# A change to a kernel

A Trainium2 kernel in raw Bass. Each change is traced through the code before it is run; then its result is given, and at the end why.

## The inputs

The reference program's inputs, by name, type and shape:

~~~text
x: float32 [16, 100, 128]
ctx_1024: float32 [16, 1444, 128]
mask_Bx1xSxS2_bf0: bool [16, 1, 100, 1444]
L0_xattn_wq_w: float32 [128, 128]
L0_xattn_wq_b: float32 [128]
L0_xattn_wk_w: float32 [128, 128]
L0_xattn_wk_b: float32 [128]
L0_xattn_wv_w: float32 [128, 128]
L0_xattn_wv_b: float32 [128]
L0_xattn_wo_w: float32 [128, 128]
L0_xattn_wo_b: float32 [128]
L0_xattn_ln_g: float32 [128]
L0_xattn_ln_b: float32 [128]
L0_ffn_router_w: float32 [128, 8]
L0_ffn_router_b: float32 [8]
L0_ffn_w1: float32 [8, 128, 1024]
L0_ffn_w2: float32 [8, 512, 128]
~~~

## The kernel

This version passes the check below. Parts that the changes do not touch are left out, as marked.

~~~python
from contextlib import ExitStack
import concourse.bass as bass
from concourse import mybir
ALU = mybir.AluOpType
# ... lines 5 to 11 stand in the diff
P = 128
LN_EPS = 1e-5
# ... lines 14 to 25 left out
def build(nc, x, params, ctx_rows, ctx_rest, mask, w1, w2, out):
    B, S, D = out.shape
    S2 = mask.shape[2]
    E, _, F2 = w1.shape
    FF = F2 // 2
    HD = D // HEADS
    assert D == P and HD == 8 and FF % P == 0 and S2 % 4 == 0
    GB = 4
    NG = B // GB
    EARLY = 2
    FULL = S2 // P
    REST = S2 - FULL * P
    CW = D + 1
    ZW = D + E
# ... lines 40 to 46 stand in the diff
    PLACES = E * CAP
    LATE_MAX = (TOKENS - P + E * (P - 1)) // P
    LATE = E + 3
# ... lines 50 to 56 stand in the diff
    out_rows = out.rearrange("b s d -> (b s) d")
    with ExitStack() as stack:
        def sb(name, shape, dtype=F32):
            return stack.enter_context(nc.sbuf_tensor(name, shape, dtype))
        def bank(name):
            return stack.enter_context(nc.psum_tensor(name, [P, 512], F32))
        def sem(name):
            return stack.enter_context(nc.semaphore(name))
        par = sb("par", [P, params.shape[1]])
        wqT, wkT, wvT, woT, wo, bk_rows, bv_rows, bo_rows, g_rows, b_rows = (par[:, n * D:(n + 1) * D] for n in range(10))
        at = 10 * D
        rw, rb_rows = par[:, at:at + E], par[:, at + E:at + 2 * E]
        bq_col, bk_col, g_col, b_col, bo_col = (par[:, at + 2 * E + n:at + 2 * E + n + 1] for n in range(5))
        ident, head_mask = sb("ident", [P, P]), sb("head_mask", [P, D])
        mean_of = sb("mean_of", [P, P])
        before, ones = sb("before", [S, S], BF16), sb("ones", [S, P], BF16)
# ... lines 73 to 76 left out
        wo_mean, woZ = sb("wo_mean", [P, 1]), sb("woZ", [P, ZW])
        bo_mean, boC = sb("bo_mean", [S, 1]), sb("boC", [S, D])
        rwC, rg, rr = sb("rwC", [P, E]), sb("rg", [P, E]), sb("rr", [P, 2 * E])
# ... lines 80 to 87 stand in the diff
        x_var, x_rstd, x_nb, x_std = (sb(n, [S, B]) for n in ("x_var", "x_rstd", "x_nb", "x_std"))
# ... lines 89 to 95 stand in the diff
        gram, s_bk, w_bv = sb("gram", [P, GB, CW]), sb("s_bk", [P, GB, D]), sb("w_bv", [P, GB, D])
        w4 = sb("w4", [P, GB])
        u_sb, m_sb = sb("u_sb", [P, GB, D]), sb("m_sb", [P, GB, D])
        ctxT = sb("ctxT", [P, GB * S])
# ... lines 100 to 102 left out
        rows = sb("rows", [S, B, ROW])
# ... lines 104 to 131 left out
        experts_f, experts_i = sb("experts_f", [P, WORDS]), sb("experts_i", [P, WORDS + 1], I32)
        first_row_i = sb("first_row_i", [P, PT], I32)
        unfilled = sb("unfilled", [P, E + PT])
# ... lines 135 to 144 stand in the diff
        bank_u, bank_m, bank_c = bank("bank_u"), bank("bank_m"), bank("bank_c")
        bank_o = [bank("bank_o0"), bank("bank_o1")]
        bank_x = bank("bank_x")
        ps_w = bank_c[:, GB * S:GB * S + GB]
        ps_mean, ps_mean_g, ps_wz = (bank_m[:, n * E:(n + 1) * E] for n in range(3))
# ... lines 150 to 167 stand in the diff
        consts_ready, wide_ready = sem("consts_ready"), sem("wide_ready")
        mean_done, rg_ready, mean_g_done = sem("mean_done"), sem("rg_ready"), sem("mean_g_done")
        rr_ready, wz_done, woZ_ready = sem("rr_ready"), sem("wz_done"), sem("woZ_ready")
        part_done, part_kept = sem("part_done"), sem("part_kept")
        gram_done, gram_kept = sem("gram_done"), sem("gram_kept")
        s_bk_ready, w_done, w4_ready, w_bv_ready = sem("s_bk_ready"), sem("w_done"), sem("w4_ready"), sem("w_bv_ready")
        u_done, u_kept, m_done, m_kept = sem("u_done"), sem("u_kept"), sem("m_done"), sem("m_kept")
        c_done, c_kept, o_done = sem("c_done"), sem("c_kept"), sem("o_done")
        res_ready, o_kept, squared = sem("res_ready"), sem("o_kept"), sem("squared")
        r_rooted, h_counted, h_rooted = sem("r_rooted"), sem("h_counted"), sem("h_rooted")
        below_ready, th_ready, e1_ready = sem("below_ready"), sem("th_ready"), sem("e1_ready")
        mask_seen_all = sem("mask_seen_all")
        choice_ready, rank_done, place_ready = sem("choice_ready"), sem("rank_done"), sem("place_ready")
        early_placed, late_placed = sem("early_placed"), sem("late_placed")
# ... lines 182 to 190 stand in the diff
        block = stack.enter_context(nc.Block())
        TILES, TILES_MAX = E + LATE, E + LATE_MAX
        def more_tiles(engine):
            engine.wait_ge(table_ready, 1)
            all_done = engine.value_load(experts_i[0:1, WORDS:WORDS + 1], min_val=0, max_val=1)
            return engine.If(all_done < 1)
        def own(h):
            return slice(h * GB, (h + 1) * GB)
        @block.sync
        def _(sp):
            def load_ctx(b):
                if b >= RING:
                    sp.wait_ge(gram_done, b - RING + 1)
                sp.dma_start(ctx_sb[:, b % RING, :], ctx_rows[b]).then_inc(ctx_in[b % RING], 16)
            def load_mask(g):
                for n in (2 * g, 2 * g + 1):
                    if n >= 2:
# ... lines 208 to 241 stand in the diff
                sp.dma_start(slots[:, t % SLOTS, :], first).then_inc(slot_in[t % SLOTS], 16)
            sp.wait_ge(early_placed, 16 * GB * EARLY)
            for e in range(E):
                load_tile(e, token_rows[e * CAP:e * CAP + P, :])
            load_mask(3)
            sp.wait_ge(late_placed, 16 * GB * (NG - EARLY))
            sp.wait_ge(first_row_ready, 1)
            def load_late(start, stop):
                for n in range(start, stop):
                    first = sp.value_load(first_row_i[0:1, n:n + 1], min_val=0, max_val=PLACES + LATE_MAX * P - P)
                    load_tile(E + n, token_rows[bass.ds(first, P), :])
            load_late(0, LATE)
            with more_tiles(sp):
                load_late(LATE, LATE_MAX)
        @block.gpsimd
        def _(pool):
            step = Steps(pool, pool_step)
            pool.memset(minus_half[:, :], -0.5).then_inc(half_set, 1)
            pool.memset(ident[:, :], 0.0).then_inc(pool_set, 1)
# ... lines 261 to 306 left out
            def place_rows(h, start=0, stop=GB):
                pool.wait_ge(place_ready, h + 1)
                if h == 0:
                    pool.wait_ge(blanked, 16)
                for b in range(h * GB + start, h * GB + stop):
                    pool.indirect_dma_start(out=token_rows[0:PLACES, :], in_=rows[:, b, :], in_offset=None,
                                            out_offset=bass.IndirectOffsetOnAxis(ap=place_i[:, b:b + 1], axis=0),
                                            bounds_check=last_place, oob_is_err=False,
                                            ).then_inc(early_placed if h < EARLY else late_placed, 16)
            def scatter(t):
                pool.wait_ge(out_ready, t + 1)
                pool.indirect_dma_start(out=out_rows[:, :], out_offset=bass.IndirectOffsetOnAxis(ap=token[:, t:t + 1], axis=0),
                                        in_=out_sb[:, t % OUTS, :], in_offset=None, bounds_check=last_token,
                                        oob_is_err=False).then_inc(out_written[t % OUTS], 16)
            def all_written(tiles):
                for n in range(OUTS):
# ... lines 323 to 334 stand in the diff
            place_rows(2, 2)
            root_h(3)
# ... lines 337 to 344 left out
            with more_tiles(pool):
                for t in range(TILES, TILES_MAX):
                    scatter(t)
                all_written(TILES_MAX)
        @block.scalar
# ... lines 350 to 360 stand in the diff
                act_.dma_start(of.rearrange("e (p k) n -> p e (k n)", p=P),
                               blank.unsqueeze(1).to_broadcast([P, E, BLANK * ROW])).then_inc(blanked, 16)
            def normalise_x(g):
                act_.wait_ge(x_nb_ready, g + 1)
                for b in range(g * GB, (g + 1) * GB):
                    last = act_.activation(xln[:, b, :], x_sb[:, b, :], ACT.Identity, bias=x_nb[:, b:b + 1],
                                           scale=x_rstd[:, b:b + 1])
                last.then_inc(xln_ready, 1)
            def keep_xT(g):
                act_.wait_ge(xlnT_done, g + 1)
                if g > 0:
                    act_.wait_ge(q_done, g)
                    act_.wait_ge(part_done, g)
                act_.activation(xlnT[:, :], bank_x[:, 0:GB * S], ACT.Copy).then_inc(xlnT_kept, 1)
            def keep_q(g):
                act_.wait_ge(q_done, g + 1)
                if g == 0:
                    act_.wait_ge(consts_ready, 1)
                act_.activation(qT[:, g * GB * S:(g + 1) * GB * S], bank_o[1][:, 0:GB * S], ACT.Identity,
                                bias=bq_dk[:, 0:1], scale=1.0 / DK).then_inc(q_kept, 1)
# ... lines 381 to 384 left out
            def keep_gram(h, pair):
                act_.wait_ge(gram_done, GB * h + 2 * pair + 2)
                if h > 0:
                    act_.wait_ge(u_done, h)
                    act_.wait_ge(w_done, h)
                act_.activation(gram[:, 2 * pair:2 * pair + 2, :],
                                bank_g[pair][:, 0:2 * CW].rearrange("p (j d) -> p j d", j=2), ACT.Copy).then_inc(gram_kept, 1)
# ... lines 392 to 409 left out
            def keep_c(h):
                act_.wait_ge(c_done, h + 1)
                if h > 0:
                    act_.wait_ge(o_done, 2 * h)
                act_.activation(ctxT[:, :], bank_c[:, 0:GB * S], ACT.Copy).then_inc(c_kept, 1)
            def squares(h):
# ... lines 416 to 418 left out
                for j in range(GB):
                    if j == 2:
                        act_.wait_ge(res_ready, 2 * h + 2)
                    last = act_.activation(square[:, j, :], res[:, j, :], ACT.Square, accum_out=sq_sum[:, j:j + 1])
                last.then_inc(squared, 1)
            def see_mask(g):
                if g > 0:
                    act_.wait_ge(mask_seen_all, GB * g)
                for b in range(g * GB, (g + 1) * GB):
                    n = b // 2
                    if b % 2 == 0:
                        act_.wait_ge(mask_in[n % 2], 16 * (n // 2 + 1))
# ... lines 431 to 439 stand in the diff
                act_.wait_ge(th_ready, h + 1)
                act_.activation(e1[:, :, :], th[:, :, :], ACT.Identity, bias=1.0, scale=-1.0).then_inc(e1_ready, 1)
            def normalise(t):
                act_.wait_ge(slot_in[t % SLOTS], 16 * (t // SLOTS + 1))
                if t >= 2:
                    act_.wait_ge(h2T_done, t - 1)
# ... lines 446 to 567 stand in the diff
            for n in range(PACK):
                step.done(v.memset(digit[:, :, n, :], float(8 ** n)))
# ... lines 570 to 576 stand in the diff
                for b in range(g * GB, (g + 1) * GB):
                    last = v.bn_aggr(x_mv[:, b, :], x_stats[:, b, :])
                last.then_inc(x_counted, 1)
            def shift_x(g):
                v.wait_ge(x_rooted, g + 1)
                v.wait_ge(x_counted, g + 1)
                v.scalar_tensor_tensor(out=x_nb[:, own(g)], in0=x_mv[:, own(g), 0], scalar=-1.0, in1=x_rstd[:, own(g)],
                                       op0=ALU.mult, op1=ALU.mult).then_inc(x_nb_ready, 1)
# ... lines 585 to 624 left out
            def prepare(g):
                v.wait_ge(xlnT_done, g + 1)
                step.then()
                step.done(v.tensor_tensor(part_a[:, own(g), :], part_a[:, own(g), :],
                                          row_consts[:, 0:E].unsqueeze(1).to_broadcast([S, GB, E]), ALU.add))
                step.done(v.tensor_tensor(xln[:, own(g), :], xln[:, own(g), :],
# ... lines 631 to 641 stand in the diff
                if h > 0:
                    v.wait_ge(m_done, h)
                v.tensor_tensor(u_sb[:, :, :], bank_u[:, :].rearrange("p (j d) -> p j d", j=GB), s_bk[:, :, :],
                                ALU.add).then_inc(u_kept, 1)
            def take_m(h):
# ... lines 647 to 654 left out
            def take_o(h):
                if h > 0:
                    v.wait_ge(squared, h)
                for half in range(2):
# ... lines 659 to 665 stand in the diff
                step.done(v.tensor_tensor(res_g[:, :, :], res[:, :, :], g_rows[0:S].unsqueeze(1).to_broadcast([S, GB, D]),
                                          ALU.mult))
            def take_x1(h):
                v.wait_ge(r_rooted, h + 1)
                step.then()
                v.wait_ge(o_kept, 2 * h + 2)
# ... lines 672 to 732 left out
            def close_first_tiles():
                step.done(v.tensor_tensor(filled[:, :], next_free[:, :], base[:, :], ALU.subtract))
                step.done(v.tensor_scalar(closed[:, :], base[:, :], float(P), None, ALU.add))
                step.then()
                step.done(v.tensor_scalar(unfilled[:, 0:E], filled[:, :], lane[:, 0:1], None, ALU.is_le))
                step.done(v.tensor_tensor(next_free[:, :], next_free[:, :], closed[:, :], ALU.max))
                step.then()
            def late_table():
# ... lines 741 to 771 left out
                v.tensor_copy(experts_i[:, 0:WORDS], experts_f[:, :]).then_inc(table_ready, 1)
                step.done(v.tensor_scalar(row_limit[:, :], tile_row[:, :], next_free[:, 0:1], None, ALU.subtract))
                step.then()
                step.done(v.scalar_tensor_tensor(out=unfilled[:, E:E + PT], in0=moved[:, :, 1], scalar=lane[:, 0:1],
                                                 in1=row_limit[:, :], op0=ALU.subtract, op1=ALU.is_le))
                step.then()
            def name_rows(t):
# ... lines 779 to 794 stand in the diff
                    v.wait_ge(out_written[t % OUTS], 16 * (t // OUTS))
                s = t % SLOTS
                v.scalar_tensor_tensor(out=out_sb[:, t % OUTS, :], in0=ps_y, scalar=slots[:, s, GATE:GATE + 1],
                                       in1=slots[:, s, 0:D], op0=ALU.mult, op1=ALU.add).then_inc(out_ready, 1)
# ... lines 799 to 879 stand in the diff
            def stay_busy(bank_, n):
                for _ in range(n):
                    pe.matmul(bank_[:, :], idle[:, 0:P], idle[:, :], start=True, stop=True)
            def gram_of(b, start=0, stop=FULL + 1):
                pair = b // 2
                to = bank_g[pair % 2][:, (b % 2) * CW:(b % 2 + 1) * CW]
                rows_of = ctx_sb[:, b % RING, :].rearrange("p (c d) -> p c d", d=CW)
                if start == 0:
                    pe.wait_ge(ctx_in[b % RING], 16 * (b // RING + 1))
                    if b >= 4 and b % 2 == 0:
                        pe.wait_ge(gram_kept, pair - 1)
# ... lines 891 to 898 stand in the diff
                pe.wait_ge(xln_ready, g + 1)
# ... lines 900 to 903 left out
                for j in range(GB):
                    last = pe.transpose(bank_x[:, j * S:(j + 1) * S], xln[:, g * GB + j, :], ident[0:S, 0:S])
                last.then_inc(xlnT_done, 1)
            def q_of(g):
                pe.wait_ge(xlnT_kept, g + 1)
                if g == 0:
                    pe.wait_ge(par_in, 16)
                else:
                    pe.wait_ge(q_kept, g)
                pe.matmul(bank_o[1][:, 0:GB * S], wqT, xlnT[:, :], start=True, stop=True).then_inc(q_done, 1)
# ... lines 914 to 926 left out
            def router_mean_g():
                pe.wait_ge(rg_ready, 1)
                pe.matmul(ps_mean_g, mean_of[:, :], rg[:, :], start=True, stop=True).then_inc(mean_g_done, 1)
# ... lines 930 to 947 left out
            def m_of(h):
                pe.wait_ge(u_kept, h + 1)
                if h > 0:
                    pe.wait_ge(m_kept, h)
                for j in range(GB):
                    last = pe.matmul(bank_m[:, j * D:(j + 1) * D], u_sb[:, j, :], wvT, start=True, stop=True)
                last.then_inc(m_done, 1)
            def c_of(h):
# ... lines 956 to 959 left out
                for j in range(GB):
                    b = h * GB + j
                    last = pe.matmul(bank_c[:, j * S:(j + 1) * S], m_sb[:, j, :], qT[:, b * S:(b + 1) * S],
                                     start=True, stop=True)
                last.then_inc(c_done, 1)
            def o_of(h):
                pe.wait_ge(c_kept, h + 1)
                if h == 0:
                    pe.wait_ge(woZ_ready, 1)
                    pe.wait_ge(q_kept, NG)
                    pe.wait_ge(part_kept, NG)
# ... lines 971 to 979 stand in the diff
                pe.wait_ge(choice_ready, h + 1)
# ... lines 981 to 989 left out
                for j in range(GB):
                    last = pe.matmul(ps_count, ones[:, :], choice[:, j, :], start=(j == 0), stop=(j == GB - 1))
# ... lines 992 to 1023 stand in the diff
                    pe.wait_ge(w2_in[t], 16)
                w2_of = w2_sb[:, bass.ds(expert, 1), :].rearrange("p o n -> p (o n)")
                for c in range(FC):
                    last = pe.matmul(ps_y, actT[:, t % 2, c * P:(c + 1) * P], w2_of[:, c * D:(c + 1) * D],
                                     start=(c == 0), stop=(c == FC - 1))
                last.then_inc(y_done, 1)
            pe.wait_ge(idle_set, 2)
# ... lines 1031 to 1116 stand in the diff
            def late(t):
                return t if t < E else (words[(t - E) // PACK] >> (3 * ((t - E) % PACK))) & 7
            experts = [late(t) for t in range(TILES_MAX)]
            def expert_of(t):
                return experts[t]
# ... lines 1122 to 1145 stand in the diff
    import numpy as np
# ... lines 1147 to 1150 left out
    x, ctx, mask, wq, bq, wk, bk, wv, bv, wo, bo, g, b, rw, rb, w1, w2 = (np.asarray(inputs[name]) for name in names)
    B, S2, D = ctx.shape
    E, FF, _ = w2.shape
    full = S2 // P
    rows = np.ones((B, P, full, D + 1), np.float32)
# ... lines 1156 to 1167 stand in the diff
    for name, a in laid.items():
        a = np.ascontiguousarray(a)
        arrays[name] = a
        args.append(nc.dram_tensor(name, a.shape, mybir.dt.from_np(a.dtype), kind="ExternalInput").ap())
# ... lines 1172 to 1174 left out
~~~

## The check

Each version is built for the chip and then run in the instruction-level simulator with its race detector on. The run must end, and the outputs must be finite and agree with the reference within bounds. A version can fail by a data race, a semaphore race, a deadlock, NaN or inf, wrong values, a read of memory that it has not written, or a refusal by the build. The simulator fills memory that was never written with NaN and refuses most reads of bytes that still belong to an earlier tile.

## Change 1, to the kernel above

~~~diff
--- before.py
+++ after.py
@@ -5,7 +5,6 @@
 ACT = mybir.ActivationFunctionType
 AX = mybir.AxisListType.X
 F32 = mybir.dt.float32
-F32R = mybir.dt.float32r
 BF16 = mybir.dt.bfloat16
 I32 = mybir.dt.int32
 U8 = mybir.dt.uint8
@@ -40,7 +39,7 @@
     TOKENS = B * S
     FC = FF // P
     MW = S2 // 4
-    RING = 5
+    RING = 8
     RSTD, NMR, GATE, TOKEN = D, D + 1, D + 2, D + 3
     ROW = D + 4
     CAP = P + (TOKENS + P - 1) // P * P
@@ -50,7 +49,7 @@
     PACK = 8
     WORDS = (LATE_MAX + PACK - 1) // PACK
     PT = WORDS * PACK
-    SLOTS, OUTS = 8, 4
+    SLOTS, OUTS = 8, 8
     BLANK = 3
     assert E <= 8 and LATE < LATE_MAX
     token_rows = nc.dram_tensor("token_rows", (PLACES + LATE_MAX * P, ROW), F32, kind="Internal").ap()
@@ -80,8 +79,7 @@
         row_consts = sb("row_consts", [S, 2 * E])
         first_w = sb("first_w", [S, GB, E])
         minus_half = sb("minus_half", [S, GB])
-        w1_raw = sb("w1_raw", [P, 2, F2])
-        w1_high, w1_low = sb("w1_high", [P, E * F2], F32R), sb("w1_low", [P, E * F2], F32R)
+        w1_sb = sb("w1_sb", [P, E, F2])
         w2_sb = sb("w2_sb", [P, E, FC * D])
         x_sb, xln = sb("x_sb", [S, B, D]), sb("xln", [S, B, D])
         x_stats, x_mv = sb("x_stats", [S, B, 6]), sb("x_mv", [S, B, 2])
@@ -89,7 +87,7 @@
         xlnT, qT = sb("xlnT", [P, GB * S]), sb("qT", [P, B * S])
         part_a, part_b = sb("part_a", [S, B, E]), sb("part_b", [S, B, E])
         ctx_sb = sb("ctx_sb", [P, RING, FULL * CW])
-        rest_sb = sb("rest_sb", [REST, B * CW])
+        rest_sb = sb("rest_sb", [P, B * CW])
         mask_sb = sb("mask_sb", [S, 2, 2 * S2], U8)
         mask_seen = sb("mask_seen", [S, GB, MW], U8)
         masked, nan_or_0 = sb("masked", [S, B]), sb("nan_or_0", [S, B], I32)
@@ -135,10 +133,9 @@
         token = sb("token", [P, E + PT], I32)
         slots = sb("slots", [P, SLOTS, ROW])
         h2 = sb("h2", [P, 2, D])
-        h2T_high, h2T_low = sb("h2T_high", [P, 2, P], F32R), sb("h2T_low", [P, 2, P], F32R)
-        space = ctx_sb[:, :, :].rearrange("p r n -> p (r n)")
-        gate_s, act, actT = (space[:, n * 2 * FF:(n + 1) * 2 * FF].rearrange("p (s f) -> p s f", s=2) for n in range(3))
-        out_sb = space[:, 6 * FF:6 * FF + OUTS * D].rearrange("p (s d) -> p s d", s=OUTS)
+        h2T = sb("h2T", [P, 2, P])
+        gate_s, actT = sb("gate_s", [P, 2, FF]), sb("actT", [P, 2, FF])
+        out_sb = sb("out_sb", [P, OUTS, D])
         unused = sb("unused", [S, 1])
         blank = slots[:, 0:BLANK, :].rearrange("p k n -> p (k n)")
         bank_g = [bank("bank_g0"), bank("bank_g1")]
@@ -150,18 +147,18 @@
         ps_rows = bank_m[0:S, 3 * E:5 * E]
         ps_part = [bank_o[0][0:S, g * GB * 2 * E:(g + 1) * GB * 2 * E] for g in range(NG)]
         ps_rank, ps_count = bank_x[0:S, 0:GB * E], bank_x[:, GB * E:GB * E + E]
-        ps_h2T, ps_y = bank_m[:, 0:P], bank_c[:, 0:D]
-        bank_actT = bank_u
-        par_in, rest_in = sem("par_in"), sem("rest_in")
-        x_in = sem("x_in")
+        last_o = [bank_u, bank_m]
+        ps_h2T, ps_y = bank_o[1][:, 0:P], bank_o[0][:, 0:D]
+        par_in = sem("par_in")
+        rest_zeroed, rest_in = sem("rest_zeroed"), [sem(f"rest_in{g}") for g in range(NG)]
+        x_in = [sem(f"x_in{g}") for g in range(NG)]
         ctx_in = [sem(f"ctx_in{s}") for s in range(RING)]
         mask_in = [sem("mask_in0"), sem("mask_in1")]
-        w1_in = [sem("w1_in0"), sem("w1_in1")]
+        w1_in = [sem(f"w1_in{e}") for e in range(E)]
         w2_in = [sem(f"w2_in{e}") for e in range(E)]
         idle_set, half_set, pool_set = sem("idle_set"), sem("half_set"), sem("pool_set")
         ident_set = sem("ident_set")
         blank_set, blanked = sem("blank_set"), sem("blanked")
-        high_kept, low_kept = sem("high_kept"), sem("low_kept")
         x_counted, x_rooted, x_nb_ready = sem("x_counted"), sem("x_rooted"), sem("x_nb_ready")
         xln_ready, xlnT_done, xlnT_kept = sem("xln_ready"), sem("xlnT_done"), sem("xlnT_kept")
         q_done, q_kept = sem("q_done"), sem("q_kept")
@@ -182,9 +179,8 @@
         first_row_ready, table_ready = sem("first_row_ready"), sem("table_ready")
         slot_in = [sem(f"slot_in{n}") for n in range(SLOTS)]
         h2_ready, h2T_done = sem("h2_ready"), sem("h2T_done")
-        h2T_high_kept, h2T_low_kept = sem("h2T_high_kept"), sem("h2T_low_kept")
+        h2T_kept = sem("h2T_kept")
         a_done, silu_done, g_done, act_ready = sem("a_done"), sem("silu_done"), sem("g_done"), sem("act_ready")
-        actT_done, actT_kept = sem("actT_done"), sem("actT_kept")
         y_done, out_ready = sem("y_done"), sem("out_ready")
         out_written = [sem(f"out_written{n}") for n in range(OUTS)]
         dve, pool_step = sem("dve_step"), sem("pool_step")
@@ -208,34 +204,48 @@
                         sp.wait_ge(mask_seen_all, 2 * (n - 1))
                     sp.dma_start(mask_sb[:, n % 2, :],
                                  mask[:, 2 * n:2 * n + 2, :].rearrange("q b k -> q (b k)")).then_inc(mask_in[n % 2], 16)
-            def load_w2(start, stop):
-                for e in range(start, stop):
-                    sp.dma_start(w2_sb[:, e, :], w2[e]).then_inc(w2_in[e], 16)
+            def load_x(g):
+                sp.dma_start(x_sb[:, own(g), :], x[g].rearrange("q (b d) -> q b d", d=D)).then_inc(x_in[g], 16)
+            def load_rest(g):
+                sp.wait_ge(rest_zeroed, g + 1)
+                sp.dma_start(rest_sb[0:REST, g * GB * CW:(g + 1) * GB * CW], ctx_rest[g]).then_inc(rest_in[g], 16)
+            def load_weights(e):
+                sp.dma_start(w1_sb[:, e, :], w1[e]).then_inc(w1_in[e], 16)
+                sp.dma_start(w2_sb[:, e, :], w2[e]).then_inc(w2_in[e], 16)
             load_ctx(0)
-            sp.dma_start(rest_sb[:, :], ctx_rest[:, :]).then_inc(rest_in, 16)
+            load_x(0)
+            load_rest(0)
             load_ctx(1)
-            for q in (slice(0, S // 16 * 16), slice(S // 16 * 16, S)):
-                sp.dma_start(x_sb[q, :, :], x[q, :, :]).then_inc(x_in, 16)
+            load_x(1)
             load_ctx(2)
             sp.dma_start(par[:, :], params[:, :]).then_inc(par_in, 16)
-            for b in range(3, 7):
+            load_ctx(3)
+            load_x(2)
+            load_x(3)
+            load_rest(1)
+            for b in range(4, RING):
                 load_ctx(b)
             load_mask(0)
-            load_ctx(7)
+            load_rest(2)
+            load_rest(3)
             load_ctx(8)
-            load_w2(0, 2)
             load_ctx(9)
+            load_ctx(10)
             load_mask(1)
-            load_ctx(10)
-            load_w2(2, 4)
+            load_weights(0)
             load_ctx(11)
+            load_weights(1)
             load_ctx(12)
-            load_w2(4, 6)
+            load_weights(2)
             load_ctx(13)
+            load_weights(3)
             load_mask(2)
             load_ctx(14)
-            load_w2(6, 8)
+            load_weights(4)
             load_ctx(15)
+            load_weights(5)
+            load_weights(6)
+            load_weights(7)
             def load_tile(t, first):
                 if t >= SLOTS:
                     sp.wait_ge(out_ready, t - SLOTS + 1)
@@ -323,12 +333,11 @@
                     pool.wait_ge(out_written[n], 16 * ((tiles - n + OUTS - 1) // OUTS))
             root_r(0)
             root_h(0)
+            place_rows(0)
             root_r(1)
-            place_rows(0)
             root_h(1)
-            place_rows(1, 0, 1)
+            place_rows(1)
             root_r(2)
-            place_rows(1, 1)
             root_h(2)
             place_rows(2, 0, 2)
             root_r(3)
@@ -350,11 +359,6 @@
         def _(act_):
             act_.wait_ge(idle_set, 2)
             act_.activation(unused[:, :], idle[0:S, 0:1], ACT.Silu)
-            def load_w1(e):
-                if e >= 2:
-                    act_.wait_ge(high_kept, e - 1)
-                    act_.wait_ge(low_kept, e - 1)
-                act_.dma_start(w1_raw[:, e % 2, :], w1[e]).then_inc(w1_in[e % 2], 16)
             def blank_tiles():
                 act_.wait_ge(blank_set, 1)
                 of = token_rows[0:PLACES].rearrange("(e c) n -> e c n", e=E)[:, 0:BLANK * P, :]
@@ -431,9 +435,6 @@
                     words = mask_sb[:, n % 2, (b % 2) * S2:(b % 2 + 1) * S2].bitcast(I32)
                     act_.activation(mask_seen[:, b % GB, :], words, ACT.Copy,
                                     accum_out=masked[:, b:b + 1]).then_inc(mask_seen_all, 1)
-            def round_high(e):
-                act_.wait_ge(w1_in[e % 2], 16 * (e // 2 + 1))
-                act_.activation(w1_high[:, e * F2:(e + 1) * F2], w1_raw[:, e % 2, :], ACT.Copy).then_inc(high_kept, 1)
             def exponents(h):
                 act_.wait_ge(below_ready, h + 1)
                 act_.activation(th[:, :, :], below[:, :, :], ACT.Tanh, scale=0.5).then_inc(th_ready, 1)
@@ -446,122 +447,92 @@
                 s = t % SLOTS
                 act_.activation(h2[:, t % 2, :], slots[:, s, 0:D], ACT.Identity, bias=slots[:, s, NMR:NMR + 1],
                                 scale=slots[:, s, RSTD:RSTD + 1]).then_inc(h2_ready, 1)
-            def keep_high(t):
+            def keep_h2T(t):
                 act_.wait_ge(h2T_done, t + 1)
                 if t >= 2:
                     act_.wait_ge(g_done, t - 1)
-                act_.activation(h2T_high[:, t % 2, :], ps_h2T, ACT.Copy).then_inc(h2T_high_kept, 1)
+                act_.activation(h2T[:, t % 2, :], ps_h2T, ACT.Copy).then_inc(h2T_kept, 1)
             def silu(t):
                 act_.wait_ge(a_done, t + 1)
                 if t >= 2:
                     act_.wait_ge(act_ready, t - 1)
                 act_.activation(gate_s[:, t % 2, :], bank_g[0][:, :], ACT.Silu).then_inc(silu_done, 1)
-            def keep_actT(t):
-                act_.wait_ge(actT_done, t + 1)
-                if t >= 2:
-                    act_.wait_ge(y_done, t - 1)
-                act_.activation(actT[:, t % 2, :], bank_actT[:, :], ACT.Copy).then_inc(actT_kept, 1)
             normalise_x(0)
-            load_w1(0)
             keep_gram(0, 0)
             normalise_x(1)
-            load_w1(1)
+            keep_xT(0)
             column_sums(0, 0)
-            keep_xT(0)
             widen()
             blank_tiles()
             keep_q(0)
-            normalise_x(2)
             keep_xT(1)
             keep_gram(0, 1)
             column_sums(0, 1)
-            round_high(0)
+            normalise_x(2)
             keep_q(1)
-            normalise_x(3)
             outer(0)
             keep_xT(2)
-            round_high(1)
+            normalise_x(3)
             keep_q(2)
+            keep_xT(3)
+            keep_c(0)
             keep_gram(1, 0)
             column_sums(1, 0)
-            keep_xT(3)
-            keep_c(0)
-            load_w1(2)
             keep_q(3)
+            squares(0)
             see_mask(0)
-            squares(0)
             keep_gram(1, 1)
             column_sums(1, 1)
-            outer(1)
-            load_w1(3)
-            round_high(2)
-            exponents(0)
-            keep_gram(2, 0)
-            column_sums(2, 0)
-            load_w1(4)
-            keep_c(1)
-            round_high(3)
-            squares(1)
-            see_mask(1)
-            keep_gram(2, 1)
-            column_sums(2, 1)
-            outer(2)
-            load_w1(5)
-            round_high(4)
-            exponents(1)
-            keep_gram(3, 0)
-            column_sums(3, 0)
-            load_w1(6)
-            keep_c(2)
-            round_high(5)
-            squares(2)
-            see_mask(2)
-            keep_gram(3, 1)
-            column_sums(3, 1)
+            for h in (1, 2):
+                outer(h)
+                exponents(h - 1)
+                keep_c(h)
+                squares(h)
+                keep_gram(h + 1, 0)
+                column_sums(h + 1, 0)
+                see_mask(h)
+                if h == NG - 2:
+                    normalise(0)
+                    keep_h2T(0)
+                    normalise(1)
+                keep_gram(h + 1, 1)
+                column_sums(h + 1, 1)
+            silu(0)
             outer(3)
-            load_w1(7)
-            round_high(6)
-            normalise(0)
+            keep_h2T(1)
             exponents(2)
-            normalise(1)
-            keep_high(0)
+            silu(1)
+            normalise(2)
             keep_c(3)
+            keep_h2T(2)
+            normalise(3)
             def tile(t, stop):
                 silu(t)
                 if t + 1 < stop:
-                    keep_high(t + 1)
-                if t == 1:
-                    squares(3)
-                if t > 0:
-                    keep_actT(t - 1)
+                    keep_h2T(t + 1)
                 if t + 2 < stop:
                     normalise(t + 2)
-            tile(0, TILES)
-            round_high(7)
-            tile(1, TILES)
+            squares(3)
+            tile(2, TILES)
             see_mask(3)
-            tile(2, TILES)
             tile(3, TILES)
             tile(4, TILES)
             exponents(3)
             for t in range(5, TILES):
                 tile(t, TILES)
-            keep_actT(TILES - 1)
             with more_tiles(act_):
                 normalise(TILES)
-                keep_high(TILES)
+                keep_h2T(TILES)
                 normalise(TILES + 1)
-                silu(TILES)
-                keep_high(TILES + 1)
-                normalise(TILES + 2)
-                for t in range(TILES + 1, TILES_MAX):
+                for t in range(TILES, TILES_MAX):
                     tile(t, TILES_MAX)
-                keep_actT(TILES_MAX - 1)
         @block.vector
         def _(v):
             step = Steps(v, dve)
             v.memset(idle[:, 0:256], 0.0).then_inc(idle_set, 1)
             v.memset(idle[:, 256:512], 0.0).then_inc(idle_set, 1)
+            for g in range(NG):
+                v.memset(rest_sb[:, g * GB * CW:(g + 1) * GB * CW], 0.0).then_inc(rest_zeroed, 1)
             v.memset(blank, 0.0).then_inc(blank_set, 1)
             for e in range(E):
                 step.done(v.memset(first_w[:, :, e], float(E - e)))
@@ -570,7 +541,7 @@
             def over(a, n=E):
                 return a.unsqueeze(2).to_broadcast([S, GB, n])
             def count_x(g):
-                v.wait_ge(x_in, 32)
+                v.wait_ge(x_in[g], 16)
                 for b in range(g * GB, (g + 1) * GB):
                     step.done(v.bn_stats(x_stats[:, b, :], x_sb[:, b, :]))
                 step.then()
@@ -631,11 +602,6 @@
                                           boC[:, :].unsqueeze(1).to_broadcast([S, GB, D]), ALU.add))
                 step.done(v.tensor_tensor(x_sb[:, own(g), :], x_sb[:, own(g), :],
                                           b_rows[0:S].unsqueeze(1).to_broadcast([S, GB, D]), ALU.add))
-            def keep_low_weights(e):
-                v.wait_ge(high_kept, e + 1)
-                of = slice(e * F2, (e + 1) * F2)
-                v.tensor_tensor(w1_low[:, of], w1_raw[:, e % 2, :], w1_high.bitcast(F32)[:, of],
-                                ALU.subtract).then_inc(low_kept, 1)
             def take_u(h):
                 v.wait_ge(u_done, h + 1)
                 v.wait_ge(s_bk_ready, 2 * (h + 1))
@@ -659,7 +625,8 @@
                     v.wait_ge(o_done, 2 * h + half + 1)
                     of = slice(2 * half, 2 * half + 2)
                     batches = slice(h * GB + 2 * half, h * GB + 2 * half + 2)
-                    rows_of = bank_o[half][0:S, 0:2 * ZW].rearrange("q (j n) -> q j n", j=2)
+                    bank_ = last_o[half] if h == NG - 1 else bank_o[half]
+                    rows_of = bank_[0:S, 0:2 * ZW].rearrange("q (j n) -> q j n", j=2)
                     v.tensor_tensor(res[:, of, :], rows_of[:, :, 0:D], xln[:, batches, :], ALU.add).then_inc(res_ready, 1)
                     v.tensor_tensor(z1[:, of, :], rows_of[:, :, D:ZW], part_b[:, batches, :], ALU.add).then_inc(o_kept, 1)
                 v.wait_ge(res_ready, 2 * h + 2)
@@ -779,16 +746,12 @@
                 v.wait_ge(slot_in[t % SLOTS], 16 * (t // SLOTS + 1))
                 step.done(v.scalar_tensor_tensor(out=token[:, t:t + 1], in0=unfilled[:, t:t + 1], scalar=SKIP,
                                                  in1=slots[:, t % SLOTS, TOKEN:TOKEN + 1], op0=ALU.mult, op1=ALU.max))
-            def keep_low(t):
-                v.wait_ge(h2T_high_kept, t + 1)
-                v.tensor_tensor(h2T_low[:, t % 2, :], ps_h2T, h2T_high.bitcast(F32)[:, t % 2, :],
-                                ALU.subtract).then_inc(h2T_low_kept, 1)
             def product(t):
                 v.wait_ge(silu_done, t + 1)
                 v.wait_ge(g_done, t + 1)
                 if t >= 2:
-                    v.wait_ge(actT_done, t - 1)
-                v.tensor_tensor(act[:, t % 2, :], gate_s[:, t % 2, :], bank_g[1][:, :], ALU.mult).then_inc(act_ready, 1)
+                    v.wait_ge(y_done, t - 1)
+                v.tensor_tensor(actT[:, t % 2, :], gate_s[:, t % 2, :], bank_g[1][:, :], ALU.mult).then_inc(act_ready, 1)
             def finish(t):
                 v.wait_ge(y_done, t + 1)
                 if t >= OUTS:
@@ -799,81 +762,64 @@
             take_parts(0)
             take_u(0)
             prepare(0)
-            keep_low_weights(0)
             take_parts(1)
+            take_m(0)
             v.wait_ge(pool_set, 15)
             step.done(v.tensor_copy(base[:, :], base_i[:, :]))
             step.done(v.tensor_copy(next_free[:, :], base_i[:, :]))
             step.done(v.tensor_copy(lane[:, :], lane_i[:, :]))
             step.done(v.tensor_copy(tile_no[:, :], tile_no_i[:, :]))
             step.done(v.tensor_copy(tile_row[:, :], tile_row_i[:, :]))
-            take_m(0)
             take_parts(2)
             prepare(1)
             take_parts(3)
             take_o(0)
-            keep_low_weights(1)
+            prepare(2)
             take_x1(0)
-            take_u(1)
-            keep_low_weights(2)
-            take_m(1)
-            choose(0)
-            place(0)
-            take_o(1)
-            prepare(2)
-            keep_low_weights(3)
-            take_x1(1)
-            take_u(2)
-            keep_low_weights(4)
-            take_m(2)
-            choose(1)
-            place(1)
-            close_first_tiles()
-            take_o(2)
             prepare(3)
-            keep_low_weights(5)
-            take_x1(2)
+            for h in (1, 2):
+                choose(h - 1)
+                take_u(h)
+                place(h - 1)
+                if h == EARLY:
+                    close_first_tiles()
+                take_m(h)
+                take_o(h)
+                take_x1(h)
+            choose(2)
             take_u(3)
+            product(0)
             take_m(3)
-            choose(2)
-            keep_low_weights(6)
+            place(2)
             name_rows(0)
-            keep_low(0)
-            place(2)
-            keep_low(1)
-            product(0)
+            product(1)
+            name_rows(1)
             take_o(3)
-            keep_low_weights(7)
-            def tile(t, stop):
-                if t + 1 < stop:
-                    keep_low(t + 1)
+            def tile(t):
                 name_rows(t)
                 product(t)
-                if t >= 2:
-                    finish(t - 2)
-            tile(1, TILES)
-            tile(2, TILES)
+                finish(t - 1)
+            finish(0)
+            name_rows(2)
+            product(2)
             take_x1(3)
-            tile(3, TILES)
+            finish(1)
+            tile(3)
             choose(3)
-            tile(4, TILES)
+            tile(4)
+            tile(5)
             place(3)
-            tile(5, TILES)
+            tile(6)
             late_table()
-            for t in range(6, TILES):
-                tile(t, TILES)
-            finish(TILES - 2)
+            for t in range(7, TILES):
+                tile(t)
             finish(TILES - 1)
             with more_tiles(v):
-                keep_low(TILES)
                 for t in range(TILES, TILES_MAX):
-                    if t + 1 < TILES_MAX:
-                        keep_low(t + 1)
                     name_rows(t)
                     product(t)
-                    if t >= TILES + 2:
-                        finish(t - 2)
-                finish(TILES_MAX - 2)
+                    if t > TILES:
+                        finish(t - 1)
                 finish(TILES_MAX - 1)
         @block.tensor
         def _(pe):
@@ -891,8 +837,8 @@
                 for c in range(start, min(stop, FULL)):
                     pe.matmul(to, rows_of[:, c, 0:D], rows_of[:, c, :], start=(c == 0), stop=False)
                 if stop > FULL:
-                    if b == 0:
-                        pe.wait_ge(rest_in, 16)
+                    if b % GB == 0:
+                        pe.wait_ge(rest_in[b // GB], 16)
                     pe.matmul(to, rest_sb[:, b * CW:b * CW + D], rest_sb[:, b * CW:(b + 1) * CW],
                               start=False, stop=True).then_inc(gram_done, 1)
             def xT_of(g):
@@ -971,9 +917,10 @@
                 else:
                     pe.wait_ge(o_kept, 2 * h)
                 for half in range(2):
+                    to = last_o[half] if h == NG - 1 else bank_o[half]
                     for j in range(2):
                         n = 2 * half + j
-                        last = pe.matmul(bank_o[half][0:S, j * ZW:(j + 1) * ZW], ctxT[:, n * S:(n + 1) * S], woZ[:, :],
+                        last = pe.matmul(to[0:S, j * ZW:(j + 1) * ZW], ctxT[:, n * S:(n + 1) * S], woZ[:, :],
                                          start=True, stop=True)
                     last.then_inc(o_done, 1)
             def ranks_of(h):
@@ -992,32 +939,28 @@
                 last.then_inc(rank_done, 1)
             def h2T_of(t):
                 pe.wait_ge(h2_ready, t + 1)
-                if t >= 1:
-                    pe.wait_ge(h2T_low_kept, t)
+                if t == 0:
+                    pe.wait_ge(o_kept, 2 * (NG - 1))
+                else:
+                    pe.wait_ge(h2T_kept, t)
                 pe.transpose(ps_h2T, h2[:, t % 2, :], ident[:, :]).then_inc(h2T_done, 1)
             def up(t, part, expert):
                 if t >= 1:
                     pe.wait_ge(*((silu_done, t) if part == 0 else (act_ready, t)))
-                elif part == 0:
-                    pe.wait_ge(gram_kept, 2 * NG)
-                if t < E:
-                    pe.wait_ge(low_kept, t + 1)
-                of = bass.ds(expert * F2 + part * FF, FF)
-                pe.wait_ge(h2T_high_kept, t + 1)
-                pe.matmul(bank_g[part][:, :], h2T_high[:, t % 2, :], w1_high[:, of], start=True, stop=False)
-                pe.matmul(bank_g[part][:, :], h2T_high[:, t % 2, :], w1_low[:, of], start=False, stop=False)
-                pe.wait_ge(h2T_low_kept, t + 1)
-                pe.matmul(bank_g[part][:, :], h2T_low[:, t % 2, :], w1_high[:, of],
-                          start=False, stop=True).then_inc((a_done, g_done)[part], 1)
-            def actT_of(t):
+                else:
+                    pe.wait_ge(gram_kept, 2 * NG - 1 + part)
+                if t < E and part == 0:
+                    pe.wait_ge(w1_in[t], 16)
+                if part == 0:
+                    pe.wait_ge(h2T_kept, t + 1)
+                w1_of = w1_sb[:, bass.ds(expert, 1), :].rearrange("p o n -> p (o n)")
+                for c in range(FC):
+                    at = part * FF + c * P
+                    last = pe.matmul(bank_g[part][:, c * P:(c + 1) * P], w1_of[:, at:at + P], h2T[:, t % 2, :],
+                                     start=True, stop=True)
+                last.then_inc((a_done, g_done)[part], 1)
+            def down(t, expert):
                 pe.wait_ge(act_ready, t + 1)
-                if t >= 1:
-                    pe.wait_ge(actT_kept, t)
-                for c in range(FC):
-                    last = pe.transpose(bank_actT[:, c * P:(c + 1) * P], act[:, t % 2, c * P:(c + 1) * P], ident[:, :])
-                last.then_inc(actT_done, 1)
-            def down(t, expert):
-                pe.wait_ge(actT_kept, t + 1)
                 if t >= 1:
                     pe.wait_ge(out_ready, t)
                 if t < E:
@@ -1031,86 +974,81 @@
             stay_busy(bank_c, 12)
             gram_of(0)
             gram_of(1)
-            gram_of(2)
+            xT_of(0)
+            gram_of(2, 0, 6)
             router_mean()
-            xT_of(0)
+            gram_of(2, 6)
+            q_of(0)
+            router_mean_g()
+            xT_of(1)
             gram_of(3, 0, 5)
-            router_mean_g()
-            gram_of(3, 5, 8)
-            q_of(0)
-            gram_of(3, 8)
             router_columns()
             part_of(0)
-            xT_of(1)
+            gram_of(3, 5)
+            q_of(1)
+            part_of(1)
             gram_of(4, 0, 5)
             u_of(0)
-            q_of(1)
-            gram_of(4, 5, 8)
-            part_of(1)
             xT_of(2)
-            gram_of(4, 8)
+            gram_of(4, 5, 9)
+            q_of(2)
+            part_of(2)
             m_of(0)
-            gram_of(5, 0, 6)
-            q_of(2)
-            gram_of(5, 6, 10)
+            gram_of(4, 9)
+            gram_of(5, 0, 3)
+            xT_of(3)
             c_of(0)
-            gram_of(5, 10)
-            part_of(2)
-            xT_of(3)
-            gram_of(6, 0, 4)
+            gram_of(5, 3, 7)
             q_of(3)
-            gram_of(6, 4, 6)
             part_of(3)
-            gram_of(6, 6)
             o_of(0)
+            gram_of(5, 7)
+            gram_of(6)
             gram_of(7)
-            gram_of(8, 0, 5)
-            u_of(1)
-            gram_of(8, 5)
-            m_of(1)
-            gram_of(9, 0, 9)
-            c_of(1)
-            gram_of(9, 9)
-            ranks_of(0)
-            gram_of(10, 0, 4)
-            o_of(1)
-            gram_of(10, 4)
-            gram_of(11)
-            gram_of(12, 0, 5)
-            u_of(2)
-            gram_of(12, 5)
-            m_of(2)
-            gram_of(13, 0, 9)
-            c_of(2)
-            gram_of(13, 9)
-            ranks_of(1)
-            gram_of(14, 0, 4)
-            o_of(2)
-            gram_of(14, 4)
-            gram_of(15)
+            for h in (1, 2):
+                b = GB * (h + 1)
+                gram_of(b, 0, 4)
+                u_of(h)
+                gram_of(b, 4, 8)
+                ranks_of(h - 1)
+                m_of(h)
+                gram_of(b, 8)
+                gram_of(b + 1, 0, 3)
+                c_of(h)
+                gram_of(b + 1, 3, 6)
+                o_of(h)
+                gram_of(b + 1, 6)
+                gram_of(b + 2)
+                if h == NG - 2:
+                    gram_of(b + 3, 0, 9)
+                    h2T_of(0)
+                    gram_of(b + 3, 9)
+                else:
+                    gram_of(b + 3)
+            up(0, 0, 0)
             u_of(3)
+            up(0, 1, 0)
+            h2T_of(1)
             m_of(3)
+            up(1, 0, 1)
+            ranks_of(2)
+            up(1, 1, 1)
+            h2T_of(2)
             c_of(3)
-            h2T_of(0)
-            ranks_of(2)
-            up(0, 0, 0)
-            h2T_of(1)
-            up(0, 1, 0)
+            down(0, 0)
             o_of(3)
             def tile(t, stop, expert_of):
                 up(t, 0, expert_of(t))
                 if t + 1 < stop:
                     h2T_of(t + 1)
                 up(t, 1, expert_of(t))
-                actT_of(t - 1)
-                if t >= 2:
-                    down(t - 2, expert_of(t - 2))
+                down(t - 1, expert_of(t - 1))
             def early(t):
                 return t
-            for t in range(1, 5):
+            for t in range(2, 6):
                 tile(t, E, early)
             ranks_of(3)
-            for t in range(5, E):
+            for t in range(6, E):
                 tile(t, E, early)
             pe.wait_ge(table_ready, 1)
             words = [pe.value_load(experts_i[0:1, w:w + 1], min_val=0, max_val=8 ** PACK - 1) for w in range(WORDS)]
@@ -1122,24 +1060,16 @@
             h2T_of(E)
             for t in range(E, TILES):
                 tile(t, TILES, expert_of)
-            actT_of(TILES - 1)
-            down(TILES - 2, expert_of(TILES - 2))
             down(TILES - 1, expert_of(TILES - 1))
             with more_tiles(pe):
                 h2T_of(TILES)
-                up(TILES, 0, expert_of(TILES))
-                h2T_of(TILES + 1)
-                up(TILES, 1, expert_of(TILES))
-                for t in range(TILES + 1, TILES_MAX):
+                for t in range(TILES, TILES_MAX):
                     up(t, 0, expert_of(t))
                     if t + 1 < TILES_MAX:
                         h2T_of(t + 1)
                     up(t, 1, expert_of(t))
-                    actT_of(t - 1)
-                    if t >= TILES + 2:
-                        down(t - 2, expert_of(t - 2))
-                actT_of(TILES_MAX - 1)
-                down(TILES_MAX - 2, expert_of(TILES_MAX - 2))
+                    if t > TILES:
+                        down(t - 1, expert_of(t - 1))
                 down(TILES_MAX - 1, expert_of(TILES_MAX - 1))
 def kernel(**inputs):
     import concourse.bacc as bacc
@@ -1156,12 +1086,14 @@
     rows[:, :, :, :D] = ctx[:, :full * P].reshape(B, P, full, D)
     rest = np.ones((S2 - full * P, B, D + 1), np.float32)
     rest[:, :, :D] = ctx[:, full * P:].transpose(1, 0, 2)
+    def by_fours(a):
+        return a.reshape(a.shape[0], B // 4, -1).transpose(1, 0, 2)
     def on_all(a):
         return np.broadcast_to(a, (P, a.shape[0]))
     params = np.concatenate([wq.T, wk.T, wv.T, wo.T, wo, on_all(bk), on_all(bv), on_all(bo), on_all(g), on_all(b), rw, on_all(rb),
                              np.stack([bq, bk, g, b, bo], axis=1)], axis=1)
-    laid = dict(x=x.transpose(1, 0, 2), params=params, ctx_rows=rows.reshape(B, P, -1),
-                ctx_rest=rest.reshape(rest.shape[0], -1), mask=mask[:, 0].transpose(1, 0, 2), w1=w1,
+    laid = dict(x=by_fours(x.transpose(1, 0, 2)), params=params, ctx_rows=rows.reshape(B, P, -1),
+                ctx_rest=by_fours(rest), mask=mask[:, 0].transpose(1, 0, 2), w1=w1,
                 w2=w2.reshape(E, FF // P, P, D).transpose(0, 2, 1, 3).reshape(E, P, FF // P * D))
     nc = bacc.Bacc("TRN2", target_bir_lowering=False, num_devices=1)
     arrays, args = {}, []
~~~

### Trace

1. The diff, hunk by hunk.
- Constants: `F32R` goes; `RING` 5 to 8; `OUTS` 4 to 8.
- Buffers: `w1_raw/high/low` become `w1_sb [P,E,F2]`; `rest_sb` has P partitions; `h2T`, `gate_s`, `actT`, `out_sb` get their own space.
- PSUM: `last_o = [bank_u, bank_m]`; `ps_h2T` in `bank_o[1]`, `ps_y` in `bank_o[0]`; `bank_actT` goes.
- Semaphores: `x_in`, `rest_in`, `w1_in` per group or expert; `rest_zeroed` and `h2T_kept` added; the high/low and `actT_*` ones go.
- sp: new load order, with `load_x`, `load_rest`, `load_weights`.
- pool: `place_rows(0)` and `place_rows(1)` move.
- act: `round_high`, `keep_actT`, `load_w1` go; the call list is reordered.
- vector: `rest_sb` memsets; `keep_low*` goes; `product` writes `actT`; `take_o(3)` reads `last_o`; reordered.
- PE: `up` has w1 stationary; `actT_of` goes; the call list is reordered.
- Host: `by_fours` for x and rest.

2. `rest_sb`: is every partition written before the closing gram matmul reads all 128? Vector memsets four group slices, each incrementing `rest_zeroed`. sp waits `rest_zeroed, g + 1`, loads rows 0:REST, and PE waits `rest_in[b // GB]` at b = 0, 4, 8, 12. The rows above REST are zero and add nothing. The chain memset, DMA, PE closes it.

3. Ring of 8: `load_ctx(8)` waits `gram_done >= 1`, `load_ctx(15)` waits 8. Slot b % 8 is reused only after gram b-8. PE waits 16 * (b // 8 + 1). No fault. Space: w1 loses more than half of its old bytes, while `ctx_sb` grows by three slots; no sum near the limit is indicated.

4. New `up`: `w1_of[:, at:at+P]` is [D, 128 features], moving is `h2T` [D, tokens], so the output is features by tokens, 128 columns per chunk in one bank. `down` uses `actT` chunks as lhsT, giving tokens by D. Each chunk is a closed group, so clearing the bits with each start harms nothing. Both operands are fp32 in SBUF and the output is in PSUM, which is legal. Tile t=2: `keep_h2T` waits `g_done 1`, `silu` waits `act_ready 1`, `product` waits `y_done 1`. Each protects its two-slot buffer.

5. PSUM moves: `h2T_of(0)` waits `o_kept, 6`, so `bank_o` has been read by `take_o(2)`. `up(0, 0, 0)` waits `gram_kept 7` for `bank_g[0]` and part 1 waits 8. `o_of(3)` waits `c_kept 4`; the waits at the head of `c_of` are left out, so its link to `m_kept` is not visible. Nothing printed contradicts it.

6. The reordered queues need a hand run, with ACT and PE each issuing in program order. First the value of FULL. The passing code calls `gram_of(5, 6, 10)` and then `gram_of(5, 10)`. With FULL below 10 both would run the closing matmul, so FULL is at least 10. The names `load_ctx(15)` and `load_mask(3)` go with B = 16, NG = 4.

7. PE opening: gram 0, gram 1, `xT_of(0)`, gram 2 (`gram_done` 3), `q_of(0)`, `xT_of(1)`, part of gram 3, `part_of(0)`, rest of gram 3 (`gram_done` 4), `q_of(1)`, `part_of(1)`. ACT: `keep_xT(0)`, `widen`, `keep_q(0)`, then `keep_xT(1)`, which needs `q_done 1` and `part_done 1`; both come before `q_of(1)`. `keep_gram(0, 1)` needs `gram_done` 4. Reached.

8. Next PE: `gram_of(4, 0, 5)`, `u_of(0)`, `xT_of(2)`, `gram_of(4, 5, 9)`, `q_of(2)`, `part_of(2)`, `m_of(0)`, `gram_of(4, 9)` (`gram_done` 5), `gram_of(5, 0, 3)`, `xT_of(3)`, `c_of(0)`, `gram_of(5, 3, 7)`, `q_of(3)`, `part_of(3)`, `o_of(0)`, and only then `gram_of(5, 7)`. Since 7 is not above FULL, `gram_of(5, 3, 7)` issues no closing matmul and no increment. At `o_of(0)`, `gram_done` is 5.

9. ACT over the same stretch: `keep_q(1)`, `outer(0)`, `keep_xT(2)`, `normalise_x(3)`, `keep_q(2)`, `keep_xT(3)` (needs `q_done 3`, `part_done 3`, both available), `keep_c(0)`, `keep_gram(1, 0)`, `column_sums(1, 0)`, `keep_q(3)`. Does `keep_gram(1, 0)` get what it needs? It waits `gram_done, GB * h + 2 * pair + 2` = 4 + 0 + 2 = 6. The sixth increment is the closing matmul of gram 5, inside `gram_of(5, 7)`.

10. Can PE get past `o_of(0)` to reach it? Under `h == 0` it waits `pe.wait_ge(q_kept, NG)` = 4. `q_kept` is incremented only in `keep_q`, once per g, so 4 needs `keep_q(3)`, which stands behind `keep_gram(1, 0)` on ACT. The circle: PE at `o_of(0)` wants `q_kept` 4 with 3 present; ACT at `keep_gram(1, 0)` wants `gram_done` 6 with 5 present. Before the change `gram_of(5, 10)` stood ahead of `q_of(3)` and `o_of(0)`, so the sixth increment came first. Now nothing breaks the cycle.

11. Could another increment help? `gram_done` is incremented only on the `rest_sb` matmul with `stop > FULL`, and every such call before `o_of(0)` has b at most 4. The Trainium skill's hang page names an unsatisfiable set of semaphore waits as a hang cause; its PSUM page states that the ScalarE queue is strict FIFO, and its TensorE page that matmuls stay in program order, so neither side can overtake.

12. Remaining places, briefly. pool: `place_rows(0)` waits `place_ready 1`, and vector runs `place(0)` before `take_x1(1)`, so `root_r(1)` is not late. `OUTS` 8: with 19 tiles, n = 7 waits 16 * 2, matching tiles 7 and 15. `by_fours` on x gives [4, S, 4*D], which `load_x` reshapes consistently.

13. Weighing: no build refusal or earlier race is seen in the printed lines, and the circle of steps 8 to 10 holds on every schedule, as it rests on two in-order queues and fixed counts. The forecast is that the run stops with PE in `o_of(0)` and ACT in `keep_gram(1, 0)`, a deadlock.

Verdict before the run: it deadlocks (chance of passing: 3 in 100).

### Result

The version was refused by the build.

~~~text
AssertionError: a register-held lhsT / LDWEIGHTS address is not supported with float32 operands
  line 824, in build: @block.tensor
  line 1062, in _: tile(t, TILES, expert_of)
  line 1041, in tile: up(t, 0, expert_of(t))
  line 959, in up: last = pe.matmul(bank_g[part][:, c * P:(c + 1) * P], w1_of[:, at:at + P], h2T[:, t % 2, :],
~~~

## Trying a fix

The message refuses a float32 lhsT at a register-held address: `w1_of[:, at:at + P]`, reached from `tile(t, TILES, expert_of)` through `up(t, 0, expert_of(t))`. For t >= E, `expert_of` is decoded from `pe.value_load`, so `bass.ds(expert, 1)` holds a register. The change made w1 stationary; before, that slice was the moving operand, as w2 still is in `down`. A repair must give late tiles a fixed lhsT address without restoring the transposes. sp can copy each late expert's w1 from DRAM into `ctx_sb`, free after gram 16; this also cures `up` under `more_tiles(pe)`. The build stopped before anything ran, so the circle of steps 8 to 10 is still there: `o_of(0)` wants `q_kept` 4, while `keep_q(3)` stands behind `keep_gram(1, 0)`, which wants `gram_done` 6. It is mended too.

~~~diff
--- before.py
+++ after.py
@@ -137,4 +137,8 @@
         gate_s, actT = sb("gate_s", [P, 2, FF]), sb("actT", [P, 2, FF])
         out_sb = sb("out_sb", [P, OUTS, D])
+        LATE_W1 = 4
+        space = ctx_sb[:, :, :].rearrange("p r n -> p (r n)")
+        w1_late = space[:, 0:LATE_W1 * F2].rearrange("p (s n) -> p s n", s=LATE_W1)
+        w1_rows = w1.rearrange("e p f -> (e p) f")
         unused = sb("unused", [S, 1])
         blank = slots[:, 0:BLANK, :].rearrange("p k n -> p (k n)")
@@ -156,4 +160,5 @@
         mask_in = [sem("mask_in0"), sem("mask_in1")]
         w1_in = [sem(f"w1_in{e}") for e in range(E)]
+        late_w1_in = [sem(f"late_w1_in{n}") for n in range(LATE_W1)]
         w2_in = [sem(f"w2_in{e}") for e in range(E)]
         idle_set, half_set, pool_set = sem("idle_set"), sem("half_set"), sem("pool_set")
@@ -261,4 +266,13 @@
                     first = sp.value_load(first_row_i[0:1, n:n + 1], min_val=0, max_val=PLACES + LATE_MAX * P - P)
                     load_tile(E + n, token_rows[bass.ds(first, P), :])
+                    w = n // PACK
+                    word = sp.value_load(experts_i[0:1, w:w + 1], min_val=0, max_val=8 ** PACK - 1)
+                    expert = (word >> (3 * (n % PACK))) & 7
+                    if n >= LATE_W1:
+                        sp.wait_ge(g_done, E + n - LATE_W1 + 1)
+                    sp.dma_start(w1_late[:, n % LATE_W1, :],
+                                 w1_rows[bass.ds(expert * P, P), :]).then_inc(late_w1_in[n % LATE_W1], 16)
+            sp.wait_ge(table_ready, 1)
+            sp.wait_ge(gram_done, B)
             load_late(0, LATE)
             with more_tiles(sp):
@@ -477,7 +491,7 @@
             keep_xT(3)
             keep_c(0)
+            keep_q(3)
             keep_gram(1, 0)
             column_sums(1, 0)
-            keep_q(3)
             squares(0)
             see_mask(0)
@@ -952,7 +966,9 @@
                 if t < E and part == 0:
                     pe.wait_ge(w1_in[t], 16)
+                elif part == 0:
+                    pe.wait_ge(late_w1_in[(t - E) % LATE_W1], 16 * ((t - E) // LATE_W1 + 1))
                 if part == 0:
                     pe.wait_ge(h2T_kept, t + 1)
-                w1_of = w1_sb[:, bass.ds(expert, 1), :].rearrange("p o n -> p (o n)")
+                w1_of = w1_sb[:, expert, :] if t < E else w1_late[:, (t - E) % LATE_W1, :]
                 for c in range(FC):
                     at = part * FF + c * P
~~~

Every lhsT now has a fixed address. Each staged copy waits `table_ready`, `gram_done` 16 and, on reuse, the `g_done` of the tile four earlier; PE waits the slot's own count. The four slots lie inside `ctx_sb`, so no space is added. `keep_q(3)` needs only `q_done` 4, which PE reaches before `o_of(0)`. Risks are the computed register offset in a DRAM access on sp, and left-out waits in `outer` and `late_table` that could close another circle. Chance of passing: 66 in 100.

The patched version passed the check.

The pass confirms that late tiles build with a fixed `lhsT` and that the simulated run meets no wait circle; the two cures were not tested apart, and the patched version was not run on a chip. The patch cures both faults and keeps w1 stationary without transposes. It gives up the direct use of resident w1 for late tiles, each reading its expert again from DRAM. `sp.wait_ge(table_ready, 1)` also holds back the first late `load_tile`, which could go before it.

## Why change 1 failed

The rule comes from the message: the build takes no register-held address for a float32 `lhsT`. Before the change every `up` had `h2T_high[:, t % 2, :]` or `h2T_low[:, t % 2, :]` there, which is static, and the register stood only in the moving operand.

The second fault falls under the rule for two in-order queues: they must not each wait for an increment that the other issues only behind its own wait. The old order closed gram 5 before `o_of(0)`, which protected it.

On a chip. The build refuses this version, so no program exists and nothing reaches a chip.

The trace in hindsight. Step 4 is where it went wrong: "Both operands are fp32 in SBUF and the output is in PSUM, which is legal." It checked dtype and memory only. It ran t = 2, where the index is an integer, and did not run `up` at t = E. The printed diff shows w1 in the second argument of `pe.matmul` with `bass.ds(expert, 1)` still in it. Step 13's statement that no build refusal is seen fell with it, and so did its forecast of a run that stops in a deadlock.

The deadlock of steps 8 to 10 recounts correctly. It was not run, since the refusal comes while the program is still being built. The patched version does not have it: `keep_q(3)` now stands before `keep_gram(1, 0)`. Step 13 should have put any build rule ahead of this hang.

To carry over. When a change swaps a matmul's operands, check whether the new `lhsT` is float32 and indexed by a value from `value_load`, and run the call at the first iteration where the index stops being a Python integer. This build refuses such an address, though it accepted one on the moving operand.
